# A change to a kernel

A Trainium2 kernel in raw Bass. Each change is traced through the code before it is run; then its result is given, and at the end why.

## The inputs

From the reference program:

~~~python
kernel_name = 'mk_early_fusion_d2_tok_img1024_r4_685913'
~~~

The reference program's inputs, by name, type and shape:

~~~text
x: float32 [16, 3, 96, 96]
txt: float32 [16, 128, 256]
L0_tok_cls_token: float32 [1, 1, 256]
L0_tok_cls_pos_embedding: float32 [1, 1, 256]
L0_tok_ln1_g: float32 [768]
L0_tok_ln1_b: float32 [768]
L0_tok_W: float32 [768, 256]
L0_tok_bias: float32 [256]
L0_tok_ln2_g: float32 [256]
L0_tok_ln2_b: float32 [256]
L0_attn_W_in: float32 [256, 560]
L0_attn_b_in: float32 [560]
L0_attn_A_log: float32 [16]
L0_attn_W_out: float32 [256, 256]
L0_attn_b_out: float32 [256]
L0_ffn_macro_w: float32 [256, 4]
L0_ffn_micro_w: float32 [4, 256, 2]
L0_ffn_gate_w: float32 [8, 256, 512]
L0_ffn_up_w: float32 [8, 256, 512]
L0_ffn_down_w: float32 [8, 512, 256]
L1_attn_Wq: float32 [256, 256]
L1_attn_bq: float32 [256]
L1_attn_Wk: float32 [256, 256]
L1_attn_bk: float32 [256]
L1_attn_Wv: float32 [256, 256]
L1_attn_bv: float32 [256]
L1_attn_Wf: float32 [256, 256]
L1_attn_bf: float32 [256]
L1_ffn_w1: float32 [4, 256, 1024]
L1_ffn_b1: float32 [4, 1024]
L1_ffn_w2: float32 [4, 1024, 256]
L1_ffn_b2: float32 [4, 256]
L1_ffn_wr: float32 [256, 4]
L1_ffn_br: float32 [4]
~~~

## The kernel

This version passes the check below. Parts that the changes do not touch are left out, as marked.

~~~python
from contextlib import ExitStack
import numpy as np
import concourse.bass as bass
from concourse import mybir
F32 = mybir.dt.float32
BF16 = mybir.dt.bfloat16
F16 = mybir.dt.float16
I32 = mybir.dt.int32
U32 = mybir.dt.uint32
ALU = mybir.AluOpType
ACT = mybir.ActivationFunctionType
AX = mybir.AxisListType.X
AXS = [mybir.AxisListType.X, mybir.AxisListType.XY]
P = 128
BATCH, TEXT, D = 16, 128, 256
GRID, PATCH, CH = 6, 16, 3
IMG = GRID * GRID + 1
SEQ = IMG + TEXT
PDIM = PATCH * PATCH * CH
PC = PDIM // P
KC = D // P
PER = 3
IT = -(-BATCH // PER)
IROWS = PER * IMG
IPAD = 112
LAST = BATCH - PER * (IT - 1)
NT = BATCH + IT
# ... lines 28 to 32 left out
G0, E0, F0 = 4, 2, 512
SLOT0 = (BATCH * SEQ + G0 * (P - 1)) // P
W0N = 2 * KC * F0 + (F0 // P) * D
E1, F1, TOPK = 4, 1024, 2
SLOT1 = (TOPK * BATCH * SEQ + E1 * (P - 1)) // P
# ... lines 38 to 47 stand in the diff
SCALE = float(D) ** -0.5
NATT = 4 * KC * D + 3 * SEQ + P + SEQ
NSM1 = 4 * KC + (F1 // P) * E1 + E1 + D
# ... lines 51 to 54 left out
class Region:
    def __init__(self, t, words, at=0):
        self.t, self.words, self.at = t, words, at
    def take(self, shape, dt=F32):
        n = int(np.prod(shape))
        words = n if dt not in (BF16, F16) else ceil_even(n) // 2
        assert self.at + words <= self.words, (self.at, words, self.words)
        ap = self.t[:, self.at:self.at + words]
        self.at += ceil_even(words)
        if dt != F32:
            ap = ap.bitcast(dt)
        if len(shape) == 1:
            return ap
        names = "abcdef"[:len(shape)]
        kw = {c: s for c, s in zip(names[1:], shape[1:])}
        return ap.rearrange(f"p ({' '.join(names)}) -> p {' '.join(names)}", **kw)
class Chain:
    def __init__(self, eng, sem):
        self.eng, self.sem, self.n, self.loop = eng, sem, 0, None
    def link(self, ins):
        ins.then_inc(self.sem, 1)
        if self.loop is None:
            self.n += 1
            self.eng.wait_ge(self.sem, self.n)
        else:
            self.loop[1] += 1
            self.eng.wait_ge(self.sem, self.loop[0] * self.loop[2] + (self.n + self.loop[1]))
# ... lines 82 to 110 left out
def batch_cols(view, t, rows):
# ... lines 112 to 114 left out
    part = view[:, :, bass.ds((t - BATCH) * (PER * SEQ), PER * SEQ)]
# ... lines 116 to 120 left out
def build(nc, txt, patches, wtok, cols, rows_a, consts, pe_table, wsmall, w0, wattn, rows_f, w1, wsmall1,
          b1rows, out, stop=99):
    with ExitStack() as ctx:
        def sb(name, shape, dt=F32):
            return ctx.enter_context(nc.sbuf_tensor(name, shape, dt))
        def sem(name):
            return ctx.enter_context(nc.semaphore(name))
        h = sb("h", [P, NT, D])
        XW, YW = G0 * E0 * W0N, 16900
        X = sb("X", [P, XW])
        Y = sb("Y", [P, YW])
        stage = sb("stage", [P, 2, CW])
        cst = sb("cst", [P, NCST])
# ... lines 134 to 138 left out
        stats = sb("stats", [P, NT, 2, 6])
# ... lines 140 to 144 left out
        rb = sb("rb", [P, 12, NT])
        rc = sb("rc", [P, 12, NT])
        oh = sb("oh", [P, TOPK, 4, NT])
        ohb = sb("ohb", [P, 4, NT], BF16)
        raf = ra.rearrange("p g t -> p (g t)")
        sm = sb("sm", [P, 32])
        hscale = sb("hscale", [P, 4])
        amax = sb("amax", [P, 4])
        gates = sb("gates", [P, TOPK, NT])
        posf = sb("posf", [P, TOPK, NT])
        pos = sb("pos", [P, TOPK, NT], U32)
# ... lines 156 to 172 stand in the diff
        rw = Region(wsm, NWS)
        wbcd = rw.take([KC, 96])
# ... lines 175 to 177 left out
        ry = Region(Y, YW)
# ... lines 179 to 182 left out
        assert rs.at <= ry.at
        wt = ry.take([PC, D])
        sS = Region(Y, YW, rs.at).take([GS])
        rows = ry.take([6, D])
# ... lines 187 to 200 stand in the diff
        xl = rd.take([2, KC, P], F16)
        sg = rd.take([2, F0])
# ... lines 203 to 210 stand in the diff
        k_cos, k_sin, k_nsin = (tab[:, i * SEQ:(i + 1) * SEQ] for i in range(3))
        k_maskA, k_maskB = tab[:, 3 * SEQ:3 * SEQ + P], tab[:, 3 * SEQ + P:4 * SEQ + P]
# ... lines 213 to 219 stand in the diff
        qT, kT = qkT[:, :, 0], qkT[:, :, 1]
        tcos = rx.take([2, KC, SEQ])
        tsin = rx.take([2, KC, SEQ])
        vb = rx.take([2, 2, D])
        sA1, sB1 = rx.take([P]), rx.take([SEQ])
        pA, pB = rx.take([P]), rx.take([SEQ])
        pT1, pT2 = rx.take([SEQ]), rx.take([SEQ - P])
# ... lines 227 to 233 stand in the diff
        wr1 = rs1.take([KC, 4])
        c_b1c = rs1.take([(F1 // P) * E1])
        c_br = rs1.take([E1])
        c_b2 = rs1.take([D])
        gb1 = rg.take([(F1 // P) * E1])
# ... lines 239 to 254 stand in the diff
        w0l = X[:, XW // 2:XW].bitcast(F16)
        text_loaded = sem("text_loaded")
# ... lines 257 to 259 left out
        zero_ready = sem("zero_ready")
        zeroed = sem("zeroed")
        zeroed1 = sem("zeroed1")
# ... lines 263 to 299 left out
        stats_ready = sem("stats_ready")
# ... lines 301 to 307 left out
        x_in = [sem("x_in0"), sem("x_in1")]
        x_tr = sem("x_tr")
        x_w = sem("x_w")
# ... lines 311 to 317 left out
        hT_hi = sem("hT_hi")
        hT_lo = sem("hT_lo")
# ... lines 320 to 327 stand in the diff
        amax_row = sem("amax_row")
        amax_all = sem("amax_all")
# ... lines 330 to 362 left out
        biased = sem("biased")
        NSMALL = 6
# ... lines 365 to 371 stand in the diff
                return e * W0N + (up * KC + k) * F0
            def w_out(e, c):
                return e * W0N + 2 * KC * F0 + c * D
            ups, y_banks = 2, (6, 6)
# ... lines 376 to 382 stand in the diff
                return (s * KC + k) * F0
            def w_out(s, c):
                return KC * F1 + (4 * s + c) * D
            ups, y_banks = 1, (6, 2)
        block = ctx.enter_context(nc.Block())
        def dump(sp):
            if stop == 1:
                sp.wait_ge(cls_placed, 48)
                sp.wait_ge(text_loaded, 16)
# ... lines 392 to 412 stand in the diff
                act.wait_ge(xn_tr, before[0] * NT + AHEAD + t + 1)
                nc.scalar.activation(x2T_[:, slot, :, :], PS[:, slot, 0:KC * P].rearrange("p (k r) -> p k r", k=KC),
                                     ACT.Copy).then_inc(x2_copied, 1)
            pipelined(act, NT, copies)
        def pe_route(pe, before, x2T_, pay_, weights, n):
            def product(t, slot):
                pe.wait_ge(x2_copied, before[1] * NT + t + 1)
# ... lines 420 to 423 left out
            for t in range(NT):
                pe.wait_ge(xn_ready, before[0] * NT + t + 1)
# ... lines 426 to 431 left out
        def pe_count(pe, done):
            pe.wait_ge(choice_ready, done + 1)
# ... lines 434 to 437 left out
        def dve_norm(dve, pay_):
            def norm(t, slot, j):
                nc.vector.tensor_scalar(pay_[:, bass.ds(t, 1), 0:D], h[:, bass.ds(t, 1), :], mv[:, bass.ds(t, 1), 0],
                                        rstd[:, bass.ds(t, 1)], ALU.subtract, ALU.mult).then_inc(xn_ready, 1)
            pipelined(dve, NT, norm)
        def moments_of_all(dve, chain, layer):
            dve.wait_ge(stats_ready, layer * NT)
# ... lines 445 to 447 left out
        def over(ap, n):
            return ap.unsqueeze(1).broadcast_to([P, n, NT])
# ... lines 450 to 459 left out
        def positions(dve, chain, choices, tiles, done):
# ... lines 461 to 467 left out
            dve.wait_ge(count_psum, done + 1)
# ... lines 469 to 494 left out
            nc.vector.tensor_copy(slote[:, 0:tiles], sf).then_inc(slots_ready, 1)
# ... lines 496 to 516 left out
            nc.tensor.matmul(PS[:, 3, 256:257], onesf[0:1, :], amax[0:1, 1:2], start=True, stop=True).then_inc(amax_psum, 1)
        def ffn_loads(sp, L):
# ... lines 519 to 526 stand in the diff
        def ffn_pe(pe, L):
            def transpose_x(i, slot, j):
                pe.wait_ge(x_in[slot], 16 * (j + (L.before + 1) // 2 + 1))
# ... lines 530 to 532 left out
            def products_in(i, s, base, slot):
                if s == 0:
                    pe.wait_ge(x_lo, L.before + i + 1)
# ... lines 536 to 544 left out
            def transpose_h(i, s):
                pe.wait_ge(h_ready, 2 * (L.before + i) + s + 1)
# ... lines 547 to 549 left out
            def product_out(i, s, base, slot):
                pe.wait_ge(hT_lo, 2 * (L.before + i) + s + 1)
                if s == 0:
                    wait_from(pe, y_copied, L.before + i + 1 - len(set(L.y_banks)))
# ... lines 554 to 562 left out
            carried = [None, None]
            def tile(i, slot, j):
# ... lines 565 to 568 left out
                if not known(i, 0):
                    last = carried[0] if slot == 1 or isinstance(i, int) and carried[1] == i - 1 else base_of(i - 1)
# ... lines 571 to 586 left out
        def ffn_act(act, L):
            def split_x(i, slot):
                act.wait_ge(x_tr, L.before + i + 1)
                nc.scalar.activation(L.xhi[:, slot].rearrange("p k r -> p (k r)"), PS[:, 7, 0:KC * P], ACT.Copy).then_inc(x_hi, 1)
# ... lines 591 to 598 left out
            def split_h(i, s):
                act.wait_ge(hT_psum, 2 * (L.before + i) + s + 1)
                nc.scalar.activation(L.hi[:, s, :, :].rearrange("p c r -> p (c r)"), PS[:, 4 + s, 0:F0], ACT.Copy,
                                     scale=L.scale)\
                    .then_inc(hT_hi, 1)
            def copy_y(i, slot, j):
# ... lines 605 to 614 stand in the diff
                if L is Layer0:
                    nonlinear(i, 0)
                if not known(i, 0):
# ... lines 618 to 625 stand in the diff
                    nonlinear(i, 1)
                split_h(i, 0)
                if L is not Layer0:
                    nonlinear(i, 1)
                if not known(i, 0):
                    copy_y(i - 1, 1 - slot, j + slot - 1)
# ... lines 632 to 648 stand in the diff
                    dve.wait_ge(x_w, i + 1)
                    dve.wait_ge(up_psum, step)
                    dve.wait_ge(act_out, step)
                    nc.vector.scalar_tensor_tensor(out=L.act_[:, s, :].unsqueeze(1), in0=PS[:, 2 + s, 0:F0].unsqueeze(1),
                                                   scalar=wall[:, bass.ds(i, 1), s], in1=L.mid[:, s, :].unsqueeze(1),
                                                   op0=ALU.mult, op1=ALU.mult).then_inc(h_ready, 1)
                else:
                    dve.wait_ge(gate_psum, step)
                    nc.vector.tensor_tensor(L.mid[:, s, :], PS[:, s, 0:F0], b1b[:, bass.ds(bias + s * F0, F0)],
                                            ALU.add).then_inc(biased, 1)
            def split_h(i, s):
                dve.wait_ge(hT_hi, 2 * (L.before + i) + s + 1)
# ... lines 661 to 677 stand in the diff
            split_h(L.tiles - 1, 1)
# ... lines 679 to 684 stand in the diff
                sp_experts1(sp)
        def act_rest(act, roots):
            roots(4)
            act_dispatch(act, (1, 0), x2T)
            act.wait_ge(logits_ready, 1)
            nc.scalar.activation(rb[:, :, :], ra[:, :, :], ACT.Sigmoid).then_inc(sig_ready, 1)
# ... lines 691 to 696 left out
        def pe_rest(pe):
            pe_route(pe, (1, 0), x2T, pay, wr0, 12)
            pe_count(pe, 0)
            pe.wait_ge(stage_free, AHEAD + XW // CW)
# ... lines 701 to 707 left out
        def tile_rows(t):
            return P if t < BATCH else IROWS if t < NT - 1 else LAST * IMG
        def pool_rest(pool):
            pool.wait_ge(zeroed, 16)
            pool.wait_ge(pay_ready, 1)
            for t in range(NT):
# ... lines 714 to 728 stand in the diff
                pool_experts1(pool)
        def dve_rest(dve, chain, inverse_roots):
            moments_of_all(dve, chain, 1)
            inverse_roots()
            dve_norm(dve, pay)
# ... lines 734 to 748 left out
            for e in range(E0):
                chain.link(nc.vector.tensor_tensor(rc[:, 0:4, :], micro[:, e], oh[:, 0], ALU.mult))
# ... lines 751 to 753 left out
            chain.link(nc.vector.reciprocal(a, a))
# ... lines 755 to 775 stand in the diff
                dve_experts1(dve, chain, inverse_roots)
# ... lines 777 to 786 stand in the diff
                    sp.dma_start(stage[:, k, :], w1[:, bass.ds((2 * n + k) * CW, CW)]).then_inc(stage_full[k], 16)
# ... lines 788 to 795 left out
        def pe_attention(pe):
# ... lines 797 to 804 left out
            def text(b, slot):
                pe.wait_ge(xn_ready, NF + IT + b + 1)
                if known(b, 0):
                    pe.wait_ge(xTi_copied, IT)
# ... lines 809 to 813 left out
            def project(b, slot):
                pe.wait_ge(xTb_copied, b + 1)
                pe.wait_ge(xTb_image, b + 1)
                for bank, w_, done in ((0, wq, q_psum), (1, wk, k_psum)):
# ... lines 818 to 821 left out
                    ins.then_inc(done, 1)
# ... lines 823 to 878 left out
        def act_attention(act, roots):
            roots(5)
            for n in range(IT):
                act.wait_ge(xn_tr, AHEAD + NF + n + 1)
                nc.scalar.activation(xTi[:, :, n * IROWS:(n + 1) * IROWS],
                                     PS[:, 7, 0:KC * P].rearrange("p (k r) -> p k r", k=KC)[:, :, 0:IROWS],
                                     ACT.Copy).then_inc(xTi_copied, 1)
            def text(b, slot):
                act.wait_ge(xn_tr, AHEAD + NF + IT + b + 1)
                nc.scalar.activation(xTb[:, slot, :, IMG:SEQ], PS[:, 7, 0:KC * P].rearrange("p (k r) -> p k r", k=KC),
                                     ACT.Copy).then_inc(xTb_copied, 1)
# ... lines 890 to 931 left out
        def pool_attention(pool):
# ... lines 933 to 940 left out
            def bias(b):
                pool.wait_ge(xn_ready, NF + IT + b + 1)
                nc.gpsimd.tensor_tensor(h[:, b, :], h[:, b, :], rowsF[:, 1, :], ALU.add).then_inc(bf_added, 1)
            def low(n):
                k = n % 2
                pool.wait_ge(w_high, XW // CW + n + 1)
# ... lines 947 to 964 left out
        def dve_attention(dve, chain, inverse_roots):
            moments_of_all(dve, chain, 2)
            inverse_roots()
            dve.wait_ge(y_done, SLOT0)
            def norm(n, t, slot):
                dve.wait_ge(xn_tr, NF + n + 1)
                nc.vector.tensor_scalar(xnF[:, slot:slot + 1, :], h[:, bass.ds(t, 1), :], mv[:, bass.ds(t, 1), 0],
                                        rstd[:, bass.ds(t, 1)], ALU.subtract, ALU.mult).then_inc(xn_ready, 1)
# ... lines 973 to 975 left out
            def rope(b):
                for i, (bank, bias, done) in enumerate(((0, c_bq, q_psum), (1, c_bk, k_psum))):
                    dve.wait_ge(done, b + 1)
# ... lines 979 to 990 left out
            def maxima(b):
# ... lines 992 to 997 left out
                nc.vector.tensor_scalar(nmax, smax, -SCALE, None, ALU.mult).then_inc(s_max, 1)
# ... lines 999 to 1004 left out
            def add_text(b):
                dve.wait_ge(bf_added, IT + b + 1)
                dve.wait_ge(pr_psum, b + 1)
                hb = h[:, bass.ds(b, 1), :]
                nc.vector.tensor_tensor(hb, PS[:, 6, 0:D].unsqueeze(1), hb, ALU.add).then_inc(h3_added, 1)
                dve.wait_ge(h3_added, b + 1)
                nc.vector.bn_stats(stats[:, bass.ds(b, 1), 0, :], hb).then_inc(stats_ready, 1)
# ... lines 1012 to 1038 left out
            for n in range(IT):
# ... lines 1040 to 1044 left out
                nc.vector.bn_stats(stats[:, BATCH + n, 0, :], h[:, BATCH + n, :]).then_inc(stats_ready, 1)
        def sp_experts1(sp):
            sp.wait_ge(h3_added, NT)
            sp.dma_start(b1b, b1rows.broadcast_to([P, E1 * F1])).then_inc(experts1_loaded, 16)
# ... lines 1049 to 1054 stand in the diff
            act.wait_ge(experts1_loaded, 32)
            nc.scalar.activation(gb1, c_b1c, ACT.Gelu).then_inc(gb_ready, 1)
            act.wait_ge(logits_ready, 3)
            nc.scalar.activation(rb[:, 0, :], rb[:, 1, :], ACT.Exp).then_inc(sig_ready, 1)
            for t in range(NT):
                act.wait_ge(gt_psum, t + 1)
                nc.scalar.activation(gT4[0:4, t, :], PS[0:4, t % 2, 0:P], ACT.Copy).then_inc(gt_copied, 1)
            act.wait_ge(scale_ready, 2)
            ffn_act(act, Layer1)
        def pe_experts1(pe):
            pe.wait_ge(experts1_loaded, 32)
            pe_route(pe, (3, 1), x2G, pay1, wr1, 4)
            pe.wait_ge(stage_free, AHEAD + XW // CW + W1W // CW)
# ... lines 1068 to 1081 left out
            for t in range(NT):
                if t >= 2:
                    pe.wait_ge(gt_copied, t - 1)
                nc.tensor.transpose(PS[0:4, t % 2, 0:P], rb[:, 4:8, t], k_ident).then_inc(gt_psum, 1)
# ... lines 1086 to 1092 left out
        def pe_gate_rows(pe, t):
# ... lines 1094 to 1096 left out
            nc.tensor.matmul(PS[:, 2 + t % 2, 0:D], gT4[0:4, t, :], rvec[0:4, :], start=True, stop=True).then_inc(gr_psum, 1)
        def pool_experts1(pool):
            pool.wait_ge(zeroed1, 16)
            pool.wait_ge(pay_ready, 2)
            for t in range(NT):
                r = tile_rows(t)
                for c in range(TOPK):
# ... lines 1104 to 1119 stand in the diff
            dve_norm(dve, pay1)
            dve.wait_ge(experts1_loaded, 32)
# ... lines 1122 to 1124 left out
            for e in range(E1):
# ... lines 1126 to 1133 left out
            nc.vector.tensor_tensor(lg, PS[:, 6, 0:4 * NT].rearrange("p (t g) -> p g t", g=4),
                                    c_br.unsqueeze(2).broadcast_to([P, 4, NT]), ALU.add).then_inc(logits_ready, 1)
# ... lines 1136 to 1140 left out
            nc.vector.tensor_tensor(rb[:, 1, :], v2, v1, ALU.subtract).then_inc(logits_ready, 1)
# ... lines 1142 to 1146 left out
            chain.link(nc.vector.tensor_tensor(rb[:, 4:8, :], oh[:, 0], over(ga, 4), ALU.mult))
            chain.link(nc.vector.tensor_tensor(rb[:, 8:12, :], oh[:, 1], over(gb_, 4), ALU.mult))
            chain.link(nc.vector.tensor_tensor(rb[:, 4:8, :], rb[:, 4:8, :], rb[:, 8:12, :], ALU.add))
            dve.wait_ge(c_psum, 1)
            chain.link(nc.vector.tensor_tensor(cvec[0:4, :], PS[0:4, 5, 0:D], c_b2[0:4, :], ALU.add))
            dve.sem_inc(c_ready, 1)
# ... lines 1153 to 1158 stand in the diff
            for t in range(NT):
                r = tile_rows(t)
# ... lines 1161 to 1163 left out
            def add_bias(a_):
                chain.link(nc.vector.tensor_reduce(amax[:, 3:4], c_b1c, AX, ALU.max, apply_absolute_value=True))
                chain.link(nc.vector.scalar_tensor_tensor(out=a_, in0=a_, scalar=float(D), in1=amax[:, 3:4],
# ... lines 1167 to 1181 stand in the diff
            sp.dma_start(wt, wtok).then_inc(small_loaded, 16)
            sp.dma_start(ccols[:, 0:20], cols).then_inc(small_loaded, 16)
            sp.dma_start(rows.rearrange("p a n -> p (a n)"), rows_a.broadcast_to([P, 6 * D])).then_inc(small_loaded, 16)
            sp.dma_start(cst[:, :], consts).then_inc(small_loaded, 16)
# ... lines 1186 to 1188 left out
            with sp.Fori(0, XW // CW // 2) as n:
                for k in range(2):
                    sp.wait_ge(stage_free, 2 * n + (k + 1))
                    sp.dma_start(stage[:, k, :], w0[:, bass.ds((2 * n + k) * CW, CW)]).then_inc(stage_full[k], 16)
            if stop <= 2:
# ... lines 1194 to 1200 stand in the diff
            for n in range(first, first + words // CW):
                cols_ = slice((n - first) * CW, (n - first + 1) * CW)
                pool.wait_ge(w_high, n + 1)
                nc.gpsimd.tensor_tensor(lo[:, cols_], stage[:, n % 2, :], hi[:, cols_], ALU.subtract)\
# ... lines 1205 to 1211 stand in the diff
            pool.wait_ge(pads_zeroed, 1)
# ... lines 1213 to 1215 left out
            split_chunks(pool, w0h, w0l, XW, 0)
# ... lines 1217 to 1219 left out
        def _(act):
# ... lines 1221 to 1225 left out
            def high_half(high, n, k, j):
                act.wait_ge(stage_full[k], 16 * (j + 1))
                nc.scalar.activation(high[:, bass.ds(n * CW, CW)], stage[:, k, :], ACT.Copy).then_inc(w_high, 1)
# ... lines 1229 to 1237 stand in the diff
                    act.wait_ge(patch_tr, 2 * j + half + 1)
                    if j >= 2:
                        act.wait_ge(tok_psum, j - 1)
                    bank = PS[:, 1 + 2 * (j % 2) + half, 0:3 * IPAD].rearrange("p (c r) -> p c r", c=3)
                    nc.scalar.activation(pT[:, j % 2, 3 * half:3 * half + 3, :], bank, ACT.Copy)\
# ... lines 1243 to 1247 left out
            for b in range(PER):
                n = IT if b < LAST else IT - 1
                act.dma_start(h[b * IMG:b * IMG + 1, BATCH:BATCH + n, :],
                              r_cls[0:1, :].unsqueeze(1).broadcast_to([1, n, D])).then_inc(cls_placed, 16)
            act.sem_inc(xT_copied, AHEAD)
            roots(3)
            def copy_xT(t, rows, slot):
# ... lines 1255 to 1258 left out
                nc.scalar.activation(batch_cols(xT, t, rows), src, ACT.Copy).then_inc(xT_copied, 1)
            act.wait_ge(pads_zeroed, 2)
            token_tiles(act, copy_xT)
            for n in range(9):
                g, c = n // 3, (n % 3) * 2 * SEQ
                act.wait_ge(bcd_psum, n + 1)
                nc.scalar.activation(sD[32 * g:32 * g + 32, c:c + 2 * SEQ], PS[64:96, n % 2 + 2, 0:2 * SEQ],
                                     ACT.Identity, bias=c_bcd[64:96, :]).then_inc(dl_copied, 1)
# ... lines 1267 to 1269 left out
            nc.scalar.activation(sA[0:96, :], sA[0:96, :], ACT.Ln, bias=1.0).then_inc(sp_ready, 1)
            act.wait_ge(delta_ready, 1)
            nc.scalar.activation(sA[0:96, :], sD[0:96, :], ACT.Exp, scale=c_nega).then_inc(decay_ready, 1)
            def gelu_z(t, rows, slot):
                for m in range(KC):
                    act.wait_ge(z_psum, t + 1)
                    ins = nc.scalar.activation(gT[:, slot, m, 0:rows], PS[:, 2 + slot, m * P:m * P + rows], ACT.Gelu,
                                               bias=c_bz[:, m:m + 1])
# ... lines 1278 to 1287 left out
        def _(pe):
# ... lines 1289 to 1334 left out
            def scan_sum():
                pe.wait_ge(sc_ready, 2)
                for t in range(NT):
# ... lines 1338 to 1340 left out
                    rows_ = P if t < BATCH else nb * IMG
                    c = SB * IMG + b * TEXT if t < BATCH else b * IMG
                    part = sA[32 * g:32 * g + 32, c:c + rows_]
# ... lines 1344 to 1374 left out
        def _(dve):
# ... lines 1376 to 1399 left out
            for j in range(IT):
                nc.vector.tensor_scalar(pt[0:IPAD, j, :], pt[0:IPAD, j, :], mv[0:IPAD, j, 0:1], rstd[0:IPAD, j:j + 1],
                                        ALU.subtract, ALU.mult).then_inc(patch_normed, 1)
# ... lines 1403 to 1415 left out
            dve.wait_ge(tok_added, IT)
# ... lines 1417 to 1433 left out
            dve.wait_ge(cls_placed, 16 * PER)
# ... lines 1435 to 1441 left out
            def norm(t, rows, slot):
                dve.wait_ge(xn_tr, t + 1)
                nc.vector.tensor_scalar(xn[:, slot, :], h[:, bass.ds(t, 1), :], mv[:, bass.ds(t, 1), 0],
                                        rstd[:, bass.ds(t, 1)], ALU.subtract, ALU.mult).then_inc(xn_ready, 1)
# ... lines 1446 to 1460 left out
            for lo, hi, at_ in ((0, IMG, 0), (IMG, SEQ, SB * IMG)):
                state, cc = (v[0:96, :].rearrange("p (b s) -> p b s", s=SEQ)[:, :, lo:hi] for v in (sS, sC))
                nc.vector.tensor_tensor(sA[0:96, at_:at_ + SB * (hi - lo)].rearrange("p (b s) -> p b s", b=SB),
                                        state, cc, ALU.mult).then_inc(sc_ready, 1)
            dve.wait_ge(y_psum, 1)
            chain.link(nc.vector.memset(yv[:, :], 0.0))
            for t in range(NT):
                g = (t if t < BATCH else (t - BATCH) * PER) // SB
                rows_ = P if t < BATCH else IROWS if t < NT - 1 else LAST * IMG
# ... lines 1470 to 1472 left out
            def add_scan(t, rows, slot):
# ... lines 1474 to 1479 left out
                nc.vector.tensor_tensor(ht, ht, r_bout[0:rows, :].unsqueeze(1), ALU.add).then_inc(hb_added, 1)
                dve.wait_ge(hb_added, t + 1)
                nc.vector.bn_stats(stats[:, bass.ds(t, 1), 0, :], h[:, bass.ds(t, 1), :]).then_inc(stats_ready, 1)
# ... lines 1483 to 1497 left out
def shape_constants():
    c = np.zeros((P, NCST), np.float32)
    c[:, 0:P] = np.eye(P)
    c[:, P:2 * P] = np.triu(np.ones((P, P)), 1)
    at = 2 * P
    valid = np.ones((P, NT))
    valid[IROWS:, BATCH:] = 0
    valid[LAST * IMG:, NT - 1] = 0
    c[:, at:at + NT] = valid; at += NT
# ... lines 1507 to 1513 stand in the diff
def rope_tables():
    freqs = (np.float32(1.0) / np.float32(10000.0) ** (np.arange(0, D, 2, dtype=np.float32) / np.float32(D)))
    ang = freqs.astype(np.float32)[:, None] * np.arange(SEQ, dtype=np.float32)[None, :]
    cos, sin = np.cos(ang).astype(np.float32), np.sin(ang).astype(np.float32)
    query, key = np.arange(P)[:, None], np.arange(SEQ)[None, :]
    mask_a = np.where(key[:, :P] <= query, 0.0, -1e30)
    mask_b = np.where(key <= query + P, 0.0, -1e30)
    return np.concatenate([cos, sin, -sin, mask_a, mask_b], 1).astype(np.float32)
def lay_out(i):
# ... lines 1523 to 1553 left out
    at = 4 * KC
# ... lines 1555 to 1582 left out
~~~

## The check

Each version is built for the chip and then run in the instruction-level simulator with its race detector on. The run must end, and the outputs must be finite and agree with the reference within bounds. A version can fail by a data race, a semaphore race, a deadlock, NaN or inf, wrong values, a read of memory that it has not written, or a refusal by the build. The simulator fills memory that was never written with NaN and refuses most reads of bytes that still belong to an earlier tile. The race detector takes semaphore waits and drains, with what follows from them, as order. Queue order serves between TensorE's matmuls and transposes, except in the row-tile case below; on another engine it does not order a compute instruction's write after an earlier compute instruction's read, whatever the distance. It also counts as data races, when nothing orders them, two engines on one PSUM bank and 32-partition quadrant, reads included; two matmuls from different row tiles of one tiling mode into one bank and quadrant; and two Pool instructions in which different Q7 cores both read or both write the same 16 partitions, the cores being counted from each operand's start partition. A wait on an engine's compute instruction covers its earlier compute instructions. Most reads of SBUF or PSUM bytes last written under another tensor's name are refused, padding included.

## Change 1, to the kernel above

~~~diff
--- before.py
+++ after.py
@@ -38,10 +38,14 @@
 HF = F1 // F0
 W1N = KC * F1 + (F1 // P) * D
 W1W = E1 * W1N
-PAY = D + 2
+PAY0 = D + E0 + 1
+PAY1 = D + 2 * E1
+TOKENS = NT * P
+DUMP = 2 * TOKENS
+RUNS = [(0, 6, P), (6, 6, P), (12, 4, P), (BATCH, IT - 1, IROWS), (NT - 1, 1, LAST * IMG)]
 CW = 1024
 NFULL = -(-BATCH * SEQ // P)
-NCST = 2 * P + NT + 4 * NT + 4 * NFULL + SLOT1
+NCST = 2 * P + NT + 4 * NT + 4 * NFULL + SLOT1 + NT
 NCOL = 22
 NWS = KC * (96 + D + D + 12)
 STOP = 5
@@ -156,17 +160,19 @@
         slotf = sb("slotf", [P, SLOT1])
         slote = sb("slote", [P, SLOT1], I32)
         PS = ctx.enter_context(nc.psum_tensor("PS", [P, 8, 512], F32))
-        xs0 = nc.dram_tensor("xs0", [SLOT0 * P, PAY], F32).ap()
-        ys0 = nc.dram_tensor("ys0", [SLOT0 * P, D], F32).ap()
-        xs1 = nc.dram_tensor("xs1", [SLOT1 * P, D], F32).ap()
-        ys1 = nc.dram_tensor("ys1", [SLOT1 * P, D], F32).ap()
+        xs0 = nc.dram_tensor("xs0", [SLOT0 * P, PAY0], F32).ap()
+        ys0 = nc.dram_tensor("ys0", [DUMP + 1, D], F32).ap()
+        xs1 = nc.dram_tensor("xs1", [SLOT1 * P, PAY1], F32).ap()
+        ys1 = nc.dram_tensor("ys1", [DUMP + 1, D], F32).ap()
+        dest = sb("dest", [P, SLOT1], U32)
         k_ident = cst[:, 0:P]
         k_upper = cst[:, P:2 * P]
         at = 2 * P
         k_valid = cst[:, at:at + NT]; at += NT
         k_reset = cst[:, at:at + 4 * NT]; at += 4 * NT
         k_fill = cst[:, at:at + 4 * NFULL].rearrange("p (g k) -> p g k", g=4); at += 4 * NFULL
-        k_slot = cst[:, at:at + SLOT1]
+        k_slot = cst[:, at:at + SLOT1]; at += SLOT1
+        k_place = cst[:, at:at + NT]
         c_g1, c_b1 = ccols[:, 0:6], ccols[:, 6:12]
         c_bz, c_bq, c_bk = ccols[:, 12:14], ccols[:, 14:16], ccols[:, 16:18]
         c_bcd, c_alog, c_nega = ccols[0:96, 18:19], ccols[0:96, 19:20], ccols[0:96, 20:21]
@@ -187,14 +193,15 @@
         r_g2, r_b2, r_tb, r_cls, r_cpos, r_bout = (rows[:, i, :] for i in range(6))
         pay_at = ry.at
         xT = ry.take([KC, PB * SEQ])
-        pay = Region(Y, YW, pay_at).take([NT, PAY])
+        pay = Region(Y, YW, pay_at).take([NT, PAY0])
         pT = ry.take([2, PC, IPAD])
         xn = ry.take([2, D])
+        x2T = xn.rearrange("p a (k r) -> p a k r", k=KC)
         gT = ry.take([2, KC, P])
-        zt = ry.take([PAY])
+        zt = ry.take([PAY1])
         petab = gT.rearrange("p a k n -> p (a k n)")[:, 0:D]
         rd = Region(Y, YW)
-        xin = rd.take([2, PAY])
+        xin = rd.take([2, PAY0])
         ybuf = rd.take([2, D])
         wall = rd.take([SLOT0, 2])
         xh = rd.take([2, KC, P], F16)
@@ -203,8 +210,7 @@
         hh = rd.take([2, F0])
         hTh = rd.take([2, 4, P], F16)
         hTl = rd.take([2, 4, P], F16)
-        gath = rd.take([4, D])
-        x2T = rd.take([2, KC, P])
+        back = rd.take([NT, D])
         rx = Region(X, XW)
         wq, wk, wv, wf = (rx.take([KC, D]) for _ in range(4))
         tab = X[:, 4 * KC * D:NATT]
@@ -213,7 +219,6 @@
         rx.at = ceil_even(NATT)
         rowsF = rx.take([2, D])
         xnF = rx.take([2, D])
-        keep = rx.at
         xTi = rx.take([KC, PB * IMG])
         xTb = rx.take([2, KC, SEQ])
         qkT = rx.take([2, 2, KC, SEQ])
@@ -227,7 +232,7 @@
         oTb = rx.take([KC, P])
         oTi = rx.take([KC, PB * IMG])
         nmax, smax, psum_, rsum = (rx.take([2]) for _ in range(4))
-        rg = Region(X, XW, keep)
+        rg = Region(X, XW)
         b1b = rg.take([E1 * F1])
         small1 = rg.take([NSM1])
         rs1 = Region(X, XW, rg.at - ceil_even(NSM1))
@@ -239,16 +244,18 @@
         gbh = rg.take([F1 // P, E1, 4], F16)
         gbl = rg.take([F1 // P, E1, 4], F16)
         cvec, rvec = rg.take([D]), rg.take([D])
-        gT4 = rg.take([NT, P])
-        pay1 = rg.take([NT, D])
+        gT4 = Region(X, XW, rg.at).take([NT, P])
+        back1 = rg.take([NT, D])
+        pay1 = rg.take([NT, PAY1])
+        back0 = pay1.rearrange("p t n -> p (t n)")[:, 0:NT * D].rearrange("p (t n) -> p t n", t=NT)
+        wall1 = rg.take([SLOT1])
         x2G = rg.take([2, KC, P])
-        x1in = rg.take([2, D])
+        x1in = rg.take([2, PAY1])
         y1buf = rg.take([2, D])
         x1h, x1l = rg.take([2, KC, P], F16), rg.take([2, KC, P], F16)
         mid1 = rg.take([2, F0])
         hh1 = rg.take([2, F0])
         h1Th, h1Tl = rg.take([2, 4, P], F16), rg.take([2, 4, P], F16)
-        gathG = rg.take([4, D])
         w1h = Y[:, 0:W1W // 2].bitcast(F16)
         w1l = Y[:, W1W // 2:W1W].bitcast(F16)
         w0h = X[:, 0:XW // 2].bitcast(F16)
@@ -320,8 +327,8 @@
         y_done = sem("y_done")
         y_copied = sem("y_copied")
         y_out = [sem("y_out0"), sem("y_out1")]
-        gathered = [sem(f"gathered{i}") for i in range(4)]
-        gath_used = sem("gath_used")
+        taken_back = [sem(f"taken_back{i}") for i in range(len(RUNS))]
+        added_back = sem("added_back")
         out_written = sem("out_written")
         slots_ready = sem("slots_ready")
         amax_ready = sem("amax_ready")
@@ -365,7 +372,7 @@
         class Layer0:
             scale, unscale = hscale[:, 0:1], hscale[:, 1:2]
             tiles, before, experts = SLOT0, 0, G0
-            rows_in, rows_out, width = xs0, ys0, PAY
+            rows_in, rows_out = xs0, ys0
             wh, wl, per_expert = w0h, w0l, E0 * W0N
             x, y, xhi, xlo, mid, act_, hi, lo = xin, ybuf, xh, xl, sg, hh, hTh, hTl
             def w_in(e, k, up):
@@ -376,7 +383,7 @@
         class Layer1:
             scale, unscale = hscale[:, 2:3], hscale[:, 3:4]
             tiles, before, experts = SLOT1, SLOT0, E1
-            rows_in, rows_out, width = xs1, ys1, D
+            rows_in, rows_out = xs1, ys1
             wh, wl, per_expert = w1h, w1l, W1N
             x, y, xhi, xlo, mid, act_, hi, lo = x1in, y1buf, x1h, x1l, mid1, hh1, h1Th, h1Tl
             def w_in(s, k, up):
@@ -392,21 +399,25 @@
             if stop == 2:
                 sp.wait_ge(hb_added, NT)
             if stop == 3:
-                sp.wait_ge(gath_used, NT)
+                sp.wait_ge(added_back, len(RUNS))
             if stop == 4:
                 sp.wait_ge(h3_added, NT)
                 sp.wait_ge(stage_free, AHEAD + XW // CW + W1W // CW)
-            if stop > 4:
-                sp.wait_ge(gath_used, NT + TOPK * NT)
             n = store_out(sp)
             sp.wait_ge(out_written, 16 * n)
         def store_out(sp, n=0):
-            sp.dma_start(out[:, IMG:SEQ, :].rearrange("b s d -> s b d"), h[:, 0:BATCH, :]).then_inc(out_written, 16)
-            n += 1
-            for b in range(BATCH):
-                r = (b % PER) * IMG
-                sp.dma_start(out[b, 0:IMG, :], h[r:r + IMG, BATCH + b // PER, :]).then_inc(out_written, 16)
-                n += 1
+            for k, (t, tiles, r) in enumerate(RUNS):
+                if stop > 4:
+                    sp.wait_ge(added_back, len(RUNS) + 2 * (k + 1))
+                if r == P:
+                    sp.dma_start(out[t:t + tiles, IMG:SEQ, :].rearrange("b s d -> s b d"), h[:, t:t + tiles, :])\
+                        .then_inc(out_written, 16)
+                    n += 1
+                    continue
+                for b in range(PER * (t - BATCH), min(BATCH, PER * (t - BATCH + tiles))):
+                    first = (b % PER) * IMG
+                    sp.dma_start(out[b, 0:IMG, :], h[first:first + IMG, BATCH + b // PER, :]).then_inc(out_written, 16)
+                    n += 1
             return n
         def act_dispatch(act, before, x2T_):
             def copies(t, slot, j):
@@ -519,8 +530,7 @@
             def load(i, slot, j):
                 if not (isinstance(i, int) and i < 2):
                     sp.wait_ge(x_tr, L.before + i - 1)
-                    if L is Layer0:
-                        sp.wait_ge(x_w, i - 1)
+                    sp.wait_ge(x_w, L.before + i - 1)
                 sp.dma_start(L.x[:, slot, :], L.rows_in[bass.ds(i * P, P), :])\
                     .then_inc(x_in[slot], 16)
             pipelined(sp, L.tiles, load)
@@ -605,10 +615,8 @@
                 act.wait_ge(y_done, L.before + i + 1)
                 if not (isinstance(j, int) and j == 0):
                     act.wait_ge(y_out[slot], 16 * ((L.before + 1) // 2 + j))
-                nc.scalar.activation(L.y[:, slot, :], PS[:, L.y_banks[slot], 0:D], ACT.Copy, scale=L.unscale).then_inc(y_copied, 1)
-            def store_y(i, slot):
-                act.wait_ge(y_copied, L.before + i + 1)
-                act.dma_start(L.rows_out[bass.ds(i * P, P), :], L.y[:, slot, :]).then_inc(y_out[slot], 16)
+                nc.scalar.activation(L.y[:, slot, :], PS[:, L.y_banks[slot], 0:D], ACT.Copy,
+                                     scale=L.unscale if L is Layer0 else wall1[:, bass.ds(i, 1)]).then_inc(y_copied, 1)
             def tile(i, slot, j):
                 if known(i, 0):
                     split_x(0, 0)
@@ -618,8 +626,6 @@
                     split_h(i - 1, 1)
                 if L is not Layer0:
                     nonlinear(i, 0)
-                if not (isinstance(i, int) and i < 2):
-                    store_y(i - 2, slot)
                 if not known(i, L.tiles - 1):
                     split_x(i + 1, 1 - slot)
                 if L is Layer0:
@@ -632,17 +638,29 @@
             pipelined(act, L.tiles, tile)
             n = L.tiles - 1
             split_h(n, 1)
-            store_y(n - 1, (n - 1) % 2)
             copy_y(n, n % 2, n // 2)
-            store_y(n, n % 2)
+        def ffn_pool(pool, L):
+            for i in range(L.tiles):
+                pool.wait_ge(x_w, L.before + i + 1)
+                pool.wait_ge(y_copied, L.before + i + 1)
+                nc.gpsimd.indirect_dma_start(out=L.rows_out, out_offset=bass.IndirectOffsetOnAxis(ap=dest[:, i:i + 1], axis=0),
+                                             in_=L.y[:, i % 2, :], in_offset=None).then_inc(y_out[i % 2], 16)
+        def take_back(sp, L, choice, buffer, tile0, n, r, done):
+            rows_ = L.rows_out[choice * TOKENS + tile0 * P:choice * TOKENS + (tile0 + n) * P, :]
+            sp.dma_start(buffer[0:r, tile0:tile0 + n, :], rows_.rearrange("(t p) n -> p t n", p=P)[0:r, :, :])\
+                .then_inc(done, 16)
         def ffn_dve(dve, L):
-            def split_x(i, slot, j):
+            def split_x(i, slot, j, e):
                 dve.wait_ge(x_hi, L.before + i + 1)
                 nc.vector.tensor_tensor(L.xlo[:, slot].rearrange("p k r -> p (k r)"), PS[:, 7, 0:KC * P],
                                         L.xhi[:, slot].rearrange("p k r -> p (k r)"), ALU.subtract).then_inc(x_lo, 1)
+                dve.wait_ge(x_in[slot], 16 * (j + (L.before + 1) // 2 + 1))
                 if L is Layer0:
-                    dve.wait_ge(x_in[slot], 16 * (j + 1))
-                    nc.vector.tensor_copy(wall[:, bass.ds(i, 1), :], L.x[:, slot:slot + 1, D:PAY]).then_inc(x_w, 1)
+                    nc.vector.tensor_copy(wall[:, bass.ds(i, 1), :], L.x[:, slot:slot + 1, D:D + E0])
+                    nc.vector.tensor_copy(dest[:, bass.ds(i, 1)], L.x[:, slot, D + E0:PAY0]).then_inc(x_w, 1)
+                else:
+                    nc.vector.tensor_scalar(wall1[:, bass.ds(i, 1)], L.x[:, slot, bass.ds(e + D, 1)], L.unscale, None, ALU.mult)
+                    nc.vector.tensor_copy(dest[:, bass.ds(i, 1)], L.x[:, slot, bass.ds(e + (D + E1), 1)]).then_inc(x_w, 1)
             def combine(i, s, bias):
                 step = 2 * (L.before + i) + s + 1
                 if L is Layer0:
@@ -661,17 +679,23 @@
                 nc.vector.scalar_tensor_tensor(out=L.lo[:, s, :, :].rearrange("p c r -> p (c r)"), in0=PS[:, 4 + s, 0:F0],
                                                scalar=L.scale, in1=L.hi[:, s, :, :].rearrange("p c r -> p (c r)"),
                                                op0=ALU.mult, op1=ALU.subtract).then_inc(hT_lo, 1)
+            def expert_of(i):
+                if L is Layer0:
+                    return None
+                return dve.value_load(slote[0:1, bass.ds(i, 1)], min_val=0, max_val=E1 - 1)
+            carried = [None, None]
             def tile(i, slot, j):
+                e = carried[0] if slot == 1 or isinstance(i, int) and carried[1] == i else expert_of(i)
                 if known(i, 0):
-                    split_x(0, 0, 0)
-                bias = None
-                if L is not Layer0:
-                    bias = dve.value_load(slote[0:1, bass.ds(i, 1)], min_val=0, max_val=E1 - 1) * F1
+                    split_x(0, 0, 0, e)
+                bias = None if L is Layer0 else e * F1
                 combine(i, 0, bias)
                 if not known(i, 0):
                     split_h(i - 1, 1)
                 if not known(i, L.tiles - 1):
-                    split_x(i + 1, 1 - slot, j + slot)
+                    following = expert_of(i + 1)
+                    split_x(i + 1, 1 - slot, j + slot, following)
+                    carried[:] = [following, i + 1 if isinstance(i, int) else None]
                 combine(i, 1, bias)
                 split_h(i, 0)
             pipelined(dve, L.tiles, tile)
@@ -679,6 +703,10 @@
         def sp_rest(sp):
             sp.wait_ge(scattered, 16 * NT)
             ffn_loads(sp, Layer0)
+            for k in range(2):
+                sp.wait_ge(y_out[k], 16 * ((SLOT0 + 1 - k) // 2))
+            for k, (t, n, r) in enumerate(RUNS):
+                take_back(sp, Layer0, 0, back, t, n, r, taken_back[k])
             if stop > 3:
                 sp_attention(sp)
             if stop > 4:
@@ -714,15 +742,7 @@
                 r = tile_rows(t)
                 nc.gpsimd.indirect_dma_start(out=xs0, out_offset=bass.IndirectOffsetOnAxis(ap=pos[0:r, 0, t:t + 1], axis=0),
                                              in_=pay[0:r, t, :], in_offset=None).then_inc(scattered, 16)
-            for k in range(2):
-                pool.wait_ge(y_out[k], 16 * ((SLOT0 + 1 - k) // 2))
-            for t in range(NT):
-                r = tile_rows(t)
-                if t >= 4:
-                    pool.wait_ge(gath_used, t - 3)
-                nc.gpsimd.indirect_dma_start(out=gath[0:r, t % 4, :], out_offset=None, in_=ys0,
-                                             in_offset=bass.IndirectOffsetOnAxis(ap=pos[0:r, 0, t:t + 1], axis=0))\
-                    .then_inc(gathered[t % 4], 16)
+            ffn_pool(pool, Layer0)
             if stop > 3:
                 pool_attention(pool)
             if stop > 4:
@@ -755,21 +775,20 @@
             chain.link(nc.vector.tensor_tensor(a, a, score, ALU.mult))
             for e in range(E0):
                 chain.link(nc.vector.tensor_tensor(pay[:, :, D + e], u[:, e, :], a, ALU.mult))
+            chain.link(nc.vector.tensor_copy(pay[:, :, D + E0], k_place))
             positions(dve, chain, 1, SLOT0, 0)
             dve.sem_inc(pay_ready, 1)
             dve.wait_ge(stage_free, AHEAD + XW // CW)
             gate_up = w0h.rearrange("p (e n) -> p e n", e=G0 * E0)[:, :, 0:2 * KC * F0]
             dve_scale(dve, chain, gate_up, 0, lambda a_: None)
             ffn_dve(dve, Layer0)
-            for t in range(NT):
-                r = tile_rows(t)
-                dve.wait_ge(gathered[t % 4], 16 * (t // 4 + 1))
-                nc.vector.tensor_tensor(h[0:r, t, :], h[0:r, t, :], gath[0:r, t % 4, :], ALU.add).then_inc(gath_used, 1)
-                if t:
-                    dve.wait_ge(gath_used, t)
-                    nc.vector.bn_stats(stats[:, t - 1, 0, :], h[:, t - 1, :]).then_inc(stats_ready, 1)
-            dve.wait_ge(gath_used, NT)
-            nc.vector.bn_stats(stats[:, NT - 1, 0, :], h[:, NT - 1, :]).then_inc(stats_ready, 1)
+            for k, (t, n, r) in enumerate(RUNS):
+                dve.wait_ge(taken_back[k], 16)
+                nc.vector.tensor_tensor(h[0:r, t:t + n, :], h[0:r, t:t + n, :], back[0:r, t:t + n, :], ALU.add)\
+                    .then_inc(added_back, 1)
+                dve.wait_ge(added_back, k + 1)
+                for i in range(t, t + n):
+                    nc.vector.bn_stats(stats[:, i, 0, :], h[:, i, :]).then_inc(stats_ready, 1)
             if stop > 3:
                 dve_attention(dve, chain, inverse_roots)
             if stop > 4:
@@ -777,10 +796,10 @@
         NF = 2 * NT
         def sp_attention(sp):
             sp.wait_ge(y_done, SLOT0)
-            sp.wait_ge(gath_used, NT)
             sp.dma_start(X[:, 0:NATT], wattn).then_inc(attn_loaded, 16)
             sp.dma_start(rowsF.rearrange("p a n -> p (a n)"), rows_f.broadcast_to([P, 2 * D])).then_inc(attn_loaded, 16)
             first = XW // CW
+            sp.wait_ge(added_back, len(RUNS))
             with sp.Fori(0, W1W // CW // 2) as n:
                 for k in range(2):
                     sp.wait_ge(stage_free, first + 2 * n + (k + 1))
@@ -1049,6 +1068,11 @@
             sp.dma_start(small1, wsmall1).then_inc(experts1_loaded, 16)
             sp.wait_ge(scattered, 16 * 3 * NT)
             ffn_loads(sp, Layer1)
+            for k in range(2):
+                sp.wait_ge(y_out[k], 16 * ((SLOT0 + 1 - k) // 2 + (SLOT1 + 1 - k) // 2))
+            for k, (t, n, r) in enumerate(RUNS):
+                take_back(sp, Layer1, 0, back0, t, n, r, taken_back[k])
+                take_back(sp, Layer1, 1, back1, t, n, r, taken_back[k])
         def act_experts1(act, roots):
             roots(6)
             act_dispatch(act, (3, 1), x2G)
@@ -1104,16 +1128,7 @@
                     nc.gpsimd.indirect_dma_start(
                         out=xs1, out_offset=bass.IndirectOffsetOnAxis(ap=pos[0:r, c, t:t + 1], axis=0),
                         in_=pay1[0:r, t, :], in_offset=None).then_inc(scattered, 16)
-            for k in range(2):
-                pool.wait_ge(y_out[k], 16 * ((SLOT0 + 1 - k) // 2 + (SLOT1 + 1 - k) // 2))
-            for n in range(TOPK * NT):
-                t, c = n // TOPK, n % TOPK
-                r = tile_rows(t)
-                if n >= 4:
-                    pool.wait_ge(gath_used, NT + n - 3)
-                nc.gpsimd.indirect_dma_start(
-                    out=gathG[0:r, n % 4, :], out_offset=None, in_=ys1,
-                    in_offset=bass.IndirectOffsetOnAxis(ap=pos[0:r, c, t:t + 1], axis=0)).then_inc(gathered[n % 4], 16)
+            ffn_pool(pool, Layer1)
         def dve_experts1(dve, chain, inverse_roots):
             moments_of_all(dve, chain, 3)
             inverse_roots()
@@ -1153,6 +1168,11 @@
             chain.link(nc.vector.tensor_tensor(rvec[0:4, :], c_b2[0:4, :], cvec[0:4, :], ALU.subtract))
             dve.wait_ge(c_psum, 2)
             chain.link(nc.vector.tensor_tensor(rvec[0:4, :], PS[0:4, 4, 0:D], rvec[0:4, :], ALU.add))
+            chain.link(nc.vector.tensor_copy(pay1[:, :, D:D + E1], rb[:, 4:8, :].rearrange("p g t -> p t g")))
+            places = rb[:, 8:12, :]
+            chain.link(nc.vector.scalar_tensor_tensor(out=places, in0=oh[:, 1], scalar=float(TOKENS), in1=over(k_place, 4),
+                                                      op0=ALU.mult, op1=ALU.add))
+            chain.link(nc.vector.tensor_copy(pay1[:, :, D + E1:PAY1], places.rearrange("p g t -> p t g")))
             positions(dve, chain, TOPK, SLOT1, 1)
             dve.sem_inc(pay_ready, 1)
             dve.sem_inc(r_ready, 1)
@@ -1167,15 +1187,12 @@
                                                           op0=ALU.mult, op1=ALU.add))
             dve_scale(dve, chain, w1h.rearrange("p (e n) -> p e n", e=E1)[:, :, 0:KC * F1], 1, add_bias)
             ffn_dve(dve, Layer1)
-            used = [(NT + 3 - k) // 4 for k in range(4)]
-            for n in range(TOPK * NT):
-                t, c = n // TOPK, n % TOPK
-                r = tile_rows(t)
-                dve.wait_ge(gathered[n % 4], 16 * (used[n % 4] + n // 4 + 1))
-                if c:
-                    dve.wait_ge(gath_used, NT + n)
-                nc.vector.scalar_tensor_tensor(out=h[0:r, t, :], in0=gathG[0:r, n % 4, :], scalar=gates[0:r, c, t:t + 1],
-                                               in1=h[0:r, t, :], op0=ALU.mult, op1=ALU.add).then_inc(gath_used, 1)
+            for k, (t, n, r) in enumerate(RUNS):
+                dve.wait_ge(taken_back[k], 16 * 3)
+                for c, part in enumerate((back0, back1)):
+                    nc.vector.tensor_tensor(h[0:r, t:t + n, :], h[0:r, t:t + n, :], part[0:r, t:t + n, :], ALU.add)\
+                        .then_inc(added_back, 1)
+                    dve.wait_ge(added_back, len(RUNS) + 2 * k + c + 1)
         @block.sync
         def _(sp):
             sp.dma_start(pt[0:IPAD, :, :], patches.rearrange("j r f -> r j f")).then_inc(patches_loaded, 16)
@@ -1194,7 +1211,7 @@
                 dump(sp)
                 return
             sp.dma_start(xs1.rearrange("(a p) n -> p a n", p=P),
-                         zt[:, 0:D].unsqueeze(1).broadcast_to([P, SLOT1, D])).then_inc(zeroed1, 16)
+                         zt.unsqueeze(1).broadcast_to([P, SLOT1, PAY1])).then_inc(zeroed1, 16)
             sp_rest(sp)
             dump(sp)
         def split_chunks(pool, hi, lo, words, first):
@@ -1205,7 +1222,8 @@
                     .then_inc(stage_free, 1)
         @block.gpsimd
         def _(pool):
-            nc.gpsimd.memset(zt, 0.0).then_inc(zero_ready, 1)
+            nc.gpsimd.memset(zt[:, 0:PAY1 - E1], 0.0).then_inc(zero_ready, 1)
+            nc.gpsimd.memset(zt[:, PAY1 - E1:PAY1], float(DUMP)).then_inc(zero_ready, 1)
             nc.gpsimd.memset(onesb[:, :], 1.0).then_inc(consts_ready, 1)
             nc.gpsimd.memset(onesf[:, :], 1.0).then_inc(consts_ready, 1)
             nc.gpsimd.memset(xT[:, :, BATCH * SEQ:], 0.0).then_inc(pads_zeroed, 1)
@@ -1229,9 +1247,9 @@
             act.wait_ge(small_loaded, 16 * NSMALL)
             chain.link(nc.scalar.activation(c_nega, c_alog, ACT.Exp))
             nc.scalar.mul(c_nega, c_nega, -1.0).then_inc(nega_ready, 1)
-            act.wait_ge(zero_ready, 1)
+            act.wait_ge(zero_ready, 2)
             act.dma_start(xs0.rearrange("(a p) n -> p a n", p=P),
-                          zt.unsqueeze(1).broadcast_to([P, SLOT0, PAY])).then_inc(zeroed, 16)
+                          zt[:, PAY1 - E1 + 1 - PAY0:PAY1 - E1 + 1].unsqueeze(1).broadcast_to([P, SLOT0, PAY0])).then_inc(zeroed, 16)
             roots(1)
             for j in range(IT):
                 for half in range(2):
@@ -1507,7 +1525,8 @@
     reset = np.ones((4, NT)); reset[:, 0] = 0
     c[:, at:at + 4 * NT] = reset.reshape(-1); at += 4 * NT
     c[:, at:at + 4 * NFULL] = np.tile(np.arange(NFULL) * P, 4); at += 4 * NFULL
-    c[:, at:at + SLOT1] = np.arange(SLOT1)
+    c[:, at:at + SLOT1] = np.arange(SLOT1); at += SLOT1
+    c[:, at:at + NT] = np.arange(P)[:, None] + P * np.arange(NT)
     return c
 def chunks(w, parts):
     return w.reshape(parts, P, -1).transpose(1, 0, 2)
~~~

### Trace

**1. The diff, hunk by hunk.**
- Constants: `PAY0` = 259, `PAY1` = 264, `TOKENS` = 22·128 = 2816, `DUMP` = 5632, five `RUNS`, `NCST` + 22.
- DRAM: `xs0`, `xs1` widened, `ys0`, `ys1` 5633 rows; new `dest`, `k_place`.
- Y: `x2T` aliases `xn`; `zt` 264 wide; `gath` replaced by `back`.
- X: `rg` starts at word 0; `back1`, `back0` (in `pay1`), `wall1`; `gT4` aliases `back1`.
- Semaphores: `taken_back[0..4]`, `added_back` replace `gathered`, `gath_used`.
- `store_out`: per run, on `added_back`.
- `ffn_loads`: `x_w` wait in both layers.
- `ffn_act`: `store_y` removed; Layer1 scale `wall1`.
- New `ffn_pool` (scatter by `dest`) and `take_back`.
- `split_x` writes `wall`, `wall1`, `dest`; `expert_of` is carried.
- SP, Pool, DVE: gathers become runs; payload columns filled.
- `sp_attention`: wait moved below the `wattn` load.
- `zt` memsets, pre-fills of `xs0`, `xs1`, constants.

**2. Pre-fill.** `zt[:, 0:260]` = 0 and `zt[:, 260:264]` = 5632. The `xs0` source is columns 264−4+1−259 = 2 to 261, 259 wide; its last column, `zt[260]`, lands on `D + E0` = 258, the destination column. `xs1` gets DUMP in 260..263, matching `e + (D + E1)`. ACT waits `zero_ready` ≥ 2. For the `xs1` fill on SP, a chain through `stage_free`, which Pool raises after both memsets, covers it.

**3. Y layout and space.** Words of `rd`: `xin` 518, `ybuf` 512, `wall` 2·SLOT0. SLOT0 = (2640+508)//128 = 24, so 48. `xh`, `xl` 256 each, `sg`, `hh` 1024 each, `hTh`, `hTl` 512 each. The sum is 4662; `back` is 4662..10294, under 16900. XW = 8·3072 = 24576. `rg`: `b1b` 4096, `small1` 300, about 300 for `gb*`, 512, `back1` 5632, `pay1` 5808, `wall1` 46 (SLOT1 = 5788//128 = 45), 512, 528, 512, 512, 2048, 1024: about 21830, which fits. New SBUF is 180 + 88 bytes.

**4. `back` over live bytes?** SP writes it after `y_out` reaches 16·12 on both slots, which follows all 24 tiles, themselves after `scattered` ≥ 16·22. Readers of `pay` and `x2T` are finished by then. The `w1h`/`w1l` split overwrites Y 0..W1W (16384), including `back`; its staging sits behind `sp.wait_ge(added_back, len(RUNS))`, so the adds come first. `ybuf` readers, the scatters, completed before the take-back.

**5. `x2T` on `xn`.** The old `xn` readers are PE transposes of the earlier phase. ACT's copy waits `xn_tr` for a later PE instruction, which covers them. DVE's last `xn` write precedes those transposes by `xn_ready`.

**6. `b1b` at X word 0, over `wq..wf`.** SP waits `h3_added` ≥ NT; `add_text` raises it after `pr_psum`, the last projection. `small1` lands at 4096.., over `tab`, read by DVE earlier than those adds. The image adds are left out.

**7. `wattn` load without `gath_used`.** It overwrites `w0h`/`w0l` after `y_done` ≥ 24 and, in SP's stream, after the `y_out` waits. All PE reads of X are covered.

**8. `ybuf` slots.** `copy_y(i)` waits `y_out[slot]` ≥ 16·(before/2 + j): i = 2 waits 16, scatter 0. Layer1 tile 0 has j = 0 and skips the wait; Layer0's use was a different buffer. Layer1 i = 2 waits 16·13: slot 0 has 12 from Layer0 plus one. One DMA per slot is in flight. Final: k = 0 gives 12+23, k = 1 gives 12+22; 45 tiles give 23 even and 22 odd. No cycle: Pool waits `x_w`, `y_copied`, both independent of Pool.

**9. `x_w` counts.** One increment per tile in both layers; SP waits `before + i − 1`, the copy of tile i−2 from the same slot. `wall1[i]` is read by ACT in `copy_y(i)` after `y_done`. PE's `product_out(i, ·)` waits `hT_lo`, raised by DVE's `split_h(i, 0)`, later than `split_x(i)`. A wait on an engine's compute instruction covers its earlier compute instructions, so `wall1[i]` is ordered.

**10. `dest` reuse.** Layer1 rewrites `dest[:, 0..23]`, read by Layer0's scatters. Chain: `y_out` → SP → `taken_back` → DVE, long before Layer1's `split_x`. The conversion fp32→U32 of integers up to 5632 is exact.

**11. Do two scatters write the same DRAM bytes unordered?** Scatter i and scatter i+1 both name `out=L.rows_out`, the whole of `ys0`. Pool issues scatter 1 after `x_w` ≥ 2 and `y_copied` ≥ 2. `copy_y(1)` has slot 1; its j argument is `j + slot − 1` from tile 2 (j = 1, slot 0), 0, so its `y_out` wait is for 0 and proves nothing. No wait on `y_out[0]` stands before scatter 1. In general scatter i+1 is ordered only after scatter i−1. The Trainium skill, "DMA: Bandwidth & Descriptors", states that two DMAs on one queue are not ordered and only the completion semaphore orders them. Real tokens have unique rows. Empty slots all carry 5632. With 2640 tokens in 3072 slots, 432 are empty. Each group's last tile is padded; those four tiles are adjacent only if a group is a single tile. Counts summing to 2640 over 4 groups need between 21 and 24 tiles. If the used tiles number under 24, the trailing empty tiles are adjacent to the last group's padded tile, and both write row 5632. For counts near 660, each group takes 6 tiles, total 24, and the padded tiles 5, 11, 17, 23 are not adjacent; uneven counts can give fewer.

**12. Layer1.** 5280 choices in 45 tiles; four experts. The minimum is 42 tiles; 45 are needed only if the padding totals 480 of at most 508, since 45·128 − 5280 = 480. Average padding is about 64 per expert, near 256 total, giving 43 tiles (224) or 44 (352). So tile 44 is very likely wholly empty and tile 43 is padded or empty. Scatter 43 waits lead to `y_out[1]` for scatter 41; scatter 44 to `y_out[0]` for scatter 42. Scatters 43 and 44 both write row 5632 of `ys1` with nothing between them. The same estimate applies to Layer0: 432 of padding is needed to fill 24 tiles, so 22 or 23 are likely, correcting the even-split case of step 11 as the less likely one. The passing code's scatters into `xs0` are also concurrent, yet they write disjoint rows; here the rows coincide.

**13. Repeated index within one DMA.** The same page says a repeated destination keeps one writer's data. Row 5632 is never read back, so values are unaffected; whether the check refuses this, the Trainium skill does not say.

**14. Take-back.** Rows read: `[0:r]` of each tile, with r = 128, 111, 37, the valid tokens only, each written once per choice (`k_place`, plus 2816 where `oh[:, 1]`). No unwritten row is read. `taken_back[k]` ≥ 48 is 16 + 32, the full count. `back0` overwrites `pay1` after `scattered` ≥ 16·66; `back1` overwrites `gT4`, read by PE before the FFN matmuls. `added_back` ends at 5 + 10; run k is stored at 5 + 2(k+1).

**15. Values.** For expert e the gate is `rb[:, 4+e]`, times `unscale`; the place is the token index plus 2816 for the second choice. `places` overwrites `rb[:, 8:12]` after chained reads; PE transposes read only 4:8. The computation of an empty tile's `slote` is left out.

**16. Weighing.** Counts, space and aliases close. The remaining fault is the write-after-write on the DUMP row by consecutive scatters on different `y_out` semaphores, data dependent but likely, first in Layer0's last tiles. The forecast is a data race in DRAM; a pass remains possible if the detector does not track indexed rows.

Verdict before the run: it fails with a data race (chance of passing: 40 in 100).

### Result

The version failed with a data race.

~~~text
RaceCondition: Single-core race (core 0)
WRITE(ys0) without proper synchronization with prior op WRITE(ys0) that updates y_out0 to 192, but this WRITE only waited on y_out0 >= 176. Both are SDMA packets (numbered per (queue, engine) ring, over the whole run, in the order their producers registered them): prior is packets on SWDGE queue 0 (qPoolDynamic) engines 8,9,10,11,12,13,14,15 (#44 on engine 0); current is packets on SWDGE queue 0 (qPoolDynamic) engines 0,1,2,3,4,5,6,7,8,9,10,11,12,13,14,15 (#45 on engine 0): the two DMAs spray these bytes over their engines differently (or the simulator does not know which engine moves which by [cut]
Prior Instruction I-484 :  PL DMACopy out=[dt.float32@ys0_set:[[256, 5633], [1, 256]]] in=[dt.float32@Y_set+518:[[16900, 128], [1, 256]], dt.uint32@dest_set+22:[[45, 128], [1, 1]], R[Pool_last_index_482]] queue=qPoolDynamic mode=Copy oob_is_err=True cce_op=AluOpType.bypass single_packet=False ant_dge_precooked=False  update:S[y_out0]+=16
Current Instruction I-489 :  PL DMACopy out=[dt.float32@ys0_set:[[256, 5633], [1, 256]]] in=[dt.float32@Y_set+774:[[16900, 128], [1, 256]], dt.uint32@dest_set+23:[[45, 128], [1, 1]], R[Pool_last_index_487]] queue=qPoolDynamic mode=Copy oob_is_err=True cce_op=AluOpType.bypass single_packet=False ant_dge_precooked=False  update:S[y_out1]+=16
~~~

## Trying a fix

Steps 11 and 12 found it: I-484 is scatter 22 (`dest_set+22`, raises `y_out0` to 192), I-489 scatter 23, whose ordering reaches only `y_out0` >= 176, scatter 20's count. Each scatter must wait for its predecessor's full completion; `ffn_pool` supplies that for both layers.

~~~diff
--- before.py
+++ after.py
@@ -644,4 +644,6 @@
                 pool.wait_ge(x_w, L.before + i + 1)
                 pool.wait_ge(y_copied, L.before + i + 1)
+                if i:
+                    pool.wait_ge(y_out[(i - 1) % 2], 16 * ((L.before + 1) // 2 + (i + 1) // 2))
                 nc.gpsimd.indirect_dma_start(out=L.rows_out, out_offset=bass.IndirectOffsetOnAxis(ap=dest[:, i:i + 1], axis=0),
                                              in_=L.y[:, i % 2, :], in_offset=None).then_inc(y_out[i % 2], 16)
~~~

Scatter 23 now waits `y_out[0]` >= 16·12 = 192, and Layer1's scatter 44 waits 16·(12 + 22) = 544 on `y_out[0]`, so writes to row `DUMP` are in sequence. Each count is exact because the next scatter on that semaphore is issued later by Pool. The wait depends only on an issued DMA, so no cycle arises. The remaining risk is an untested fault in attention or Layer1, especially around the moved X tiles. Chance of passing: 79 in 100.

The patched version passed the check.

The pass bears out the missing order in Layer0, as reported. For Layer1 it shows only that the run is clean with the wait in place; the patched version was not run on a chip. The wait cures the fault, giving up all overlap between consecutive scatters, including pairs that share no row; only scatters that both write row `DUMP` need that order. In the forecast, "Layer1's scatter 44 waits 16·(12 + 22) = 544 on `y_out[0]`" names the wrong semaphore: `(44 - 1) % 2` selects `y_out[1]`, which scatter 43 raises to 544. The forecast's "writes to row `DUMP` are in sequence" holds only between scatters: the empty slots of one tile still write that row within one DMA, where no wait can stand.

## Why change 1 failed

The deciding rule comes from the Trainium skill, "DMA: Bandwidth & Descriptors": a wait on the first DMA's completion semaphore, not their common queue, orders a second DMA's write after the first one's write. Even within one ring a write is not ordered after an earlier write.

Before the change, `store_y` wrote tile i to its own block of rows, so unordered stores shared no bytes.

The checker objects, yet `take_back` reads only rows below 2·2816 = 5632, so the contested row is never read. By the printed code the wait changes no output; it orders writes whose data nothing uses.

The trace in hindsight. Steps 11 and 12 decided it; their tile counts were estimates, and the run named Layer0's last two tiles.

Step 3, "about 300 for `gb*`": 32 + 64 + 64 = 160 words, so the total is 21690, not 21830.

Step 6, "over `tab`": `tab` is X 2048..2836, which `b1b` (0..4096) covers; `small1` at 4096..4396 falls on `xTi`, which starts at 3860.

Step 7, "overwrites `w0h`/`w0l`": the load covers X 0..2836 only, inside `w0h` (0..12288).

Step 8, "both independent of Pool": `copy_y` waits on `y_out[slot]`, raised by Pool's scatter i−2; there is still no cycle.

On step 16's doubt, the run failed at this pair while earlier unordered pairs went unreported, so the detector likely tracks indexed rows. Step 13's repeated index stands in the patched version, unrefused. The failing run did not reach Layer1's pair 43/44. Steps 2, 5, 6 and 15 rested on left-out lines.

To carry over. When block stores become indexed scatters and padded slots are sent to one dump row, check whether two scatters that no completion wait orders can both hit that row. With two buffer slots, a wait per slot orders scatter i only after scatter i−2, not after scatter i−1.
